# A change to a kernel

A Trainium2 kernel in raw Bass. Each change is traced through the code before it is run; then its result is given, and at the end why.

## The inputs

From the reference program:

~~~python
kernel_name = 'mk_metaformer_d1_conv_nhwc256_r4_9af472'
~~~

The reference program's inputs, by name, type and shape:

~~~text
x: float32 [2, 32, 32, 64]
L0_conv_W_prep: float32 [64, 1280]
L0_conv_b_prep: float32 [1280]
L0_conv_intrinsic: float32 [8, 15, 15, 65]
L0_conv_W_fin: float32 [256, 64]
L0_conv_b_fin: float32 [64]
L0_ffn_Wr: float32 [64, 8]
L0_ffn_br: float32 [8]
L0_ffn_ln_g: float32 [8, 64]
L0_ffn_ln_b: float32 [8, 64]
L0_ffn_W1: float32 [8, 64, 256]
L0_ffn_b1: float32 [8, 256]
L0_ffn_W2: float32 [8, 256, 64]
L0_ffn_b2: float32 [8, 64]
~~~

## The kernel

This version passes the check below. Parts that the changes do not touch are left out, as marked.

~~~python
from contextlib import ExitStack
import concourse.bass as bass
from concourse import mybir
F32 = mybir.dt.float32
F32R = mybir.dt.float32r
I32 = mybir.dt.int32
BF16 = mybir.dt.bfloat16
ALU = mybir.AluOpType
ACT = mybir.ActivationFunctionType
AX = mybir.AxisListType
P = 128
C = 64
NH, HD = 8, 32
WH = 8
WT = WH * WH
NW = 32
NPAIR = NW // 2
NG = NPAIR // 4
TOK = NW * WT
SIDE = 2 * WH - 1
NREL = SIDE * SIDE
NE, HID = 8, 256
EPS_C, EPS_T, EPS_S = 1e-6, 1e-5, 1e-5
QN, Q, K_, KM, V = range(5)
LAG = 16
KINDS = [QN, QN, KM, KM, Q, Q]
def make_plan():
    plan = [(("b1",), 3, 1)] + [(("xt", j), (0, 1, 2, 7)[j], 1) for j in range(NG)]
    def prep(c, n):
        return [(("bd", c, n), 4 + n, 1 if c else 2)]
# ... lines 31 to 89 left out
def metaformer_kernel(nc, x, W_prep, b_prep, rel, rel0, W_fin, b_fin, Wr, br, ln_g, ln_b, W1, b1,
                      W2, b2, out):
    before, at_fill, at_drain = {}, {}, {}
# ... lines 93 to 100 left out
        before[use] = (bank, open_part.pop(bank, drains[bank]))
# ... lines 102 to 104 left out
    with ExitStack() as ctx:
        sem = lambda name: ctx.enter_context(nc.semaphore(name))
        bank_filled = [sem(f"bank{b}_filled") for b in range(8)]
        bank_drained = [sem(f"bank{b}_drained") for b in range(8)]
        PS = [ctx.enter_context(nc.psum_tensor(f"PS{b}", [P, 512], F32)) for b in range(8)]
        def filled(*use):
            return bank_filled[at_fill[use][0]], at_fill[use][1]
        def drained(*use):
            return bank_drained[at_drain[use][0]], at_drain[use][1]
        base = 16640
        arena = ctx.enter_context(nc.sbuf_tensor("arena", [P, (229344 - base - 512) // 4], F32))
        cursor = [base]
        def sb(name, shape, dt=F32, at=None):
            size = 2 if dt == BF16 else 4
            for n in shape[1:]:
                size *= n
            size = -(-size // 32) * 32
            where = at if at is not None else cursor
            t = nc.alloc_sbuf_tensor_at(name, shape, dt, offset=where[0])
            where[0] += size
            return t
        XR = sb("XR", [P, NPAIR, C])
        W2s = sb("W2s", [P, 16, C])
        KT = sb("KT", [P, 2, TOK])
        XC = sb("XC", [P, TOK], F32R)
        WVH = sb("WVH", [P, 256], F32R)
        WVL = sb("WVL", [P, 256], F32R)
        WF = sb("WF", [P, 2, C])
        IDN = sb("IDN", [P, P])
        IDB = sb("IDB", [P, P], BF16)
        ONES2 = sb("ONES2", [P, 32])
        SEL = sb("SEL", [24, 4, P], BF16)
        TRI = sb("TRI", [P, NE, NE], BF16)
        BP = sb("BP", [P, 10])
# ... lines 139 to 141 left out
        LNG = sb("LNG", [P, NE])
        BRB = sb("BRB", [P, NE])
        WRs = sb("WRs", [P, NE])
        WRR = sb("WRR", [P, 2, NE], F32R)
        MV = sb("MV", [P, NPAIR, 2])
        RZ = sb("RZ", [P, 3, NG, 4])
        NHALF = sb("NHALF", [P, 32])
        BNS = sb("BNS", [P, 4, 6])
        tn_at = [cursor[0]]
        TN = sb("TN", [P, NPAIR, 4, 2, WT])
        tm_at = [cursor[0]]
        TM = sb("TM", [P, P, WT])
        bd_at = [[cursor[0]], [cursor[0] + 32768]]
        BD = [sb(f"BD{n}", [P, 2, 4, 1024]) for n in range(2)]
        region = cursor[0]
        XN = sb("XN", [P, NPAIR, 2, C], at=tm_at)
        CEN = sb("CEN", [P, P], at=tm_at)
        LNB = sb("LNB", [C, NE], at=tm_at)
        BFB = sb("BFB", [P, C], at=tm_at)
        RB = sb("RB", [NH, NREL], at=tm_at)
        EB = sb("EB", [NH, WH, SIDE, WH], at=tm_at)
        RS = sb("RS", [P, NPAIR], at=tm_at)
        VE = sb("VE", [P, NPAIR], at=tm_at)
        RA = sb("RA", [P, NPAIR], at=tm_at)
        NB = sb("NB", [P, NPAIR], at=tm_at)
        WS = sb("WS", [P, 1280], at=tm_at)
        REL = sb("REL", [P, 2, 2, NREL], at=tm_at)
        PN = sb("PN", [P, 2, WH, SIDE, WH], at=tm_at)
        W1E = sb("W1E", [C, NE * HID], at=tn_at)
        r_at = [region]
        WHI = sb("WHI", [P, 1024], F32R, at=r_at)
        WLO = sb("WLO", [P, 1024], F32R, at=r_at)
        XS = sb("XS", [P, NW, WT], F32R, at=r_at)
        ab_at = [r_at[0]]
        PM = sb("PM", [P, 2, WH, SIDE, WH], at=r_at)
        BI = sb("BI", [P, 4, WT], at=r_at)
        STG = [sb(f"STG{n}", [P, 2, 1024], at=r_at) for n in range(2)]
        late = [region]
        OR = sb("OR", [P, 8, 4, 2, HD + 1], at=late)
        ON = sb("ON", [P, 4, 2, 4, HD], at=late)
        ONT = sb("ONT", [P, 4, 2, P], at=late)
        VA = sb("VA", [P, 4, 4, 2], at=late)
        VB = sb("VB", [P, 4, 4, 2], at=late)
        RSC = sb("RSC", [P, 4, 4, 2], at=late)
        PX = sb("PX", [P, 4, NE], at=late)
        M1 = sb("M1", [P, 4], at=late)
        WARM = sb("WARM", [P, 1], at=tm_at)
        AR = sb("AR", [P, 4, NE], at=late)
        G3 = sb("G3", [P, 4, 3, NE], BF16, at=late)
        ab_at[0] = max(ab_at[0], late[0])
        SR = [sb(f"SR{n}", [P, 512], at=ab_at) for n in range(3)]
        SQ = [sb(f"SQ{n}", [P, 512], at=ab_at) for n in range(2)]
        BV = [sb(f"BV{n}", [P, NH, 2, HD + 1], at=ab_at) for n in range(3)]
        rest = [ab_at[0]]
        SSB = sb("SSB", [P, 512], at=rest)
        LG = sb("LG", [P, 4, NE], at=rest)
        PR = sb("PR", [P, 4, NE], at=rest)
        Z = sb("Z", [P, 4, C], at=rest)
        Z2 = sb("Z2", [P, 4, 2, C], at=rest)
        CG = sb("CG", [P, 4, NE, NE], at=rest)
        CE = sb("CE", [P, 4, NE, NE], BF16, at=rest)
        assert rest[0] <= 229344, rest
        W1H = sb("W1H", [P, NE * HID], F32R, at=bd_at[0])
        W1L = sb("W1L", [P, NE * HID], F32R, at=bd_at[0])
        X2 = sb("X2", [P, TOK], F32R, at=bd_at[0])
        W1R = sb("W1R", [P, 4, HID], at=bd_at[0])
        GT = sb("GT", [24, TOK], BF16, at=bd_at[0])
        HR = [sb(f"HR{n}", [P, 512], at=bd_at[1]) for n in range(4)]
        GB = [sb(f"GB{n}", [P, 512], at=bd_at[1]) for n in range(2)]
        AC = [sb(f"AC{n}", [P, 512], at=bd_at[1]) for n in range(2)]
        GM = sb("GM", [P, 512], at=bd_at[1])
        scratch = nc.dram_tensor("bias_rows", [NH, WH, SIDE * WH], F32).ap()
        x_in = [sem(f"x_in{j}") for j in range(NG)]
        wprep_in = sem("wprep_in")
        w1e_in = sem("w1e_in")
        lnb_in = sem("lnb_in")
        b1_in = sem("b1_in")
        rel_in = sem("rel_in")
        rel0_in = sem("rel0_in")
        small_in = sem("small_in")
        bias_out = sem("bias_out")
        bias_in = sem("bias_in")
        w1r_in = sem("w1r_in")
        result_out = sem("result_out")
        dve_step = sem("dve_step")
        act_step = sem("act_step")
        pool_step = sem("pool_step")
        consts_ready = sem("consts_ready")
        bd_zeroed = sem("bd_zeroed")
        bv_zeroed = sem("bv_zeroed")
        pm_ready = sem("pm_ready")
        pn_ready = sem("pn_ready")
        bias_rows = sem("bias_rows_ready")
        whi_ready = sem("whi_ready")
        wlo_ready = sem("wlo_ready")
        mv_ready = sem("mv_ready")
        rsc_ready = sem("rsc_ready")
        rz_ready = sem("rz_ready")
        wvh_ready = sem("wvh_ready")
        wvl_ready = sem("wvl_ready")
        xchi_ready = sem("xchi_ready")
        bd_in = [sem(f"bd_in{n}") for n in range(2)]
        half_zeroed = sem("half_zeroed")
        half_spread = sem("half_spread")
        rx_ready = sem("rx_ready")
        xn_ready = sem("xn_ready")
        xn2_ready = sem("xn2_ready")
        xhi_ready = sem("xhi_ready")
        sq_ready = sem("sq_ready")
        on_ready = sem("on_ready")
        wrh_ready = sem("wrh_ready")
        wrr_ready = sem("wrr_ready")
        z2_ready = sem("z2_ready")
        x2hi_ready = sem("x2hi_ready")
        arg_ready = sem("arg_ready")
        tanh_ready = sem("tanh_ready")
        g3_ready = sem("g3_ready")
        w1h_ready = sem("w1h_ready")
        w1l_ready = sem("w1l_ready")
        down_done = sem("down_done")
        gate_done = sem("gate_done")
        sq_used = sem("sq_used")
        xb_ready = sem("xb_ready")
        def moved(c):
            return bd_in[c % 2], 4 * 16 * ((c + 1) // 2)
        block = ctx.enter_context(nc.Block())
        @block.sync
        def _(sp):
            for j in range(NG):
                sp.dma_start(XR[:, 4 * j:4 * j + 4, :], x[:, 4 * j:4 * j + 4, :]).then_inc(x_in[j], 16)
            sp.dma_start(W1E[:, :].rearrange("p (e h) -> p e h", e=NE), W1).then_inc(w1e_in, 16)
            sp.dma_start(WS[0:C, :], W_prep).then_inc(wprep_in, 16)
            sp.dma_start(WS[C:P, :], W_prep).then_inc(wprep_in, 16)
            sp.dma_start(B1[:, :], b1).then_inc(b1_in, 16)
            sp.dma_start(REL[:, :, :, :], rel).then_inc(rel_in, 16)
            for dst, src in ((BP[:, :], b_prep),
                             (B2[:, :], b2), (LNG[0:C, :], ln_g), (LNG[C:P, :], ln_g),
                             (BFB[:, :], b_fin.partition_broadcast(P)),
                             (BRB[:, :], br.partition_broadcast(P)), (WRs[0:C, :], Wr), (WRs[C:P, :], Wr),
                             (WF[:, :, :], W_fin), (W2s[:, :, :], W2)):
                sp.dma_start(dst, src).then_inc(small_in, 16)
            for c in range(1, 6):
                for n in range(4):
                    sp.wait_ge(*drained("bd", c, n))
                if c == 1:
                    sp.wait_ge(bd_zeroed, 2)
                else:
                    sp.wait_ge(*filled("t", 8 * (c - 2) + 7))
                for h in range(4):
                    r = slice(HD * h, HD * h + HD)
                    sp.dma_start(BD[c % 2][r, :, h, :], STG[c % 2][r, :, :]).then_inc(bd_in[c % 2], 16)
                if c == 1:
                    sp.wait_ge(bias_rows, 1)
                    sp.dma_start(scratch, EB[:, :, :, :].rearrange("h j r c -> h j (r c)")).then_inc(bias_out, 16)
                    sp.wait_ge(bias_out, 16)
                    for g in range(2):
                        for oy in range(WH):
                            lo = (WH - 1 - oy) * WH
                            src = scratch[4 * g:4 * g + 4, :, lo:lo + WT].rearrange("h j i -> j h i")
                            r0 = g * C + oy * WH
                            sp.dma_start(BI[r0:r0 + WH, :, :], src).then_inc(bias_in, 16)
            sp.wait_ge(*filled("score", NPAIR // 2 - 1))
            for half in range(2):
                if half:
                    sp.wait_ge(w1l_ready, 4)
                for d in range(2):
                    sp.dma_start(W1R[d * C:d * C + C, :, :], W1[:, 4 * half:4 * half + 4, :]).then_inc(w1r_in, 16)
            for j in range(NG):
                sp.wait_ge(*drained("out", j))
                sp.dma_start(out[:, 4 * j:4 * j + 4, :], XR[:, 4 * j:4 * j + 4, :]).then_inc(result_out, 16)
            sp.wait_ge(result_out, 16 * NG)
        N_SMALL = 10
        NDVE = 3
        @block.gpsimd
        def _(pool):
            n = [0]
            def step(ins):
                n[0] += 1
                ins.then_inc(pool_step, 1)
                pool.wait_ge(pool_step, n[0])
            pool.dma_start(LNB[:, :], ln_b).then_inc(lnb_in, 16)
            pool.dma_start(RB[:, :], rel0).then_inc(rel0_in, 16)
            step(pool.memset(IDN[:, :], 0.0))
            pool.affine_select(out=IDN[:, :], in_=IDN[:, :], compare_op=ALU.not_equal, fill=1.0, base=0,
                               pattern=[[-1, P]], channel_multiplier=1).then_inc(consts_ready, 1)
            step(pool.memset(NHALF[:, :], -0.5))
            step(pool.memset(BD[0][:, 0, 2:4, :], 0.0))
            step(pool.memset(BD[0][:, 1, 0:2, :], 0.0))
            pool.memset(BD[0][:, 1, 2:4, :], 0.0).then_inc(bd_zeroed, 1)
            pool.wait_ge(bd_zeroed, 1)
            pool.wait_ge(whi_ready, 1)
            nc.gpsimd.tensor_tensor(WLO[:, :], WS[:, 0:V * 256], WHI[:, :].bitcast(F32),
                                    ALU.subtract).then_inc(wlo_ready, 1)
            pool.wait_ge(wlo_ready, 1)
            pool.memset(BD[1][:, :, :, :], 0.0).then_inc(bd_zeroed, 1)
            step(pool.memset(CEN[:, :], 0.0))
            step(pool.memset(CEN[0:C, 0:C], -1.0 / WT))
            step(pool.memset(CEN[C:P, C:P], -1.0 / WT))
            pool.wait_ge(consts_ready, 1)
            pool.tensor_tensor(CEN[:, :], CEN[:, :], IDN[:, :], ALU.add).then_inc(consts_ready, 1)
            pool.wait_ge(rel_in, 16)
            for ij in range(WH):
                src = REL[:, 1, :, :].rearrange("p g (r c) -> p g r c", c=SIDE)
                pool.tensor_copy(PM[:, :, ij, :, :], src[:, :, :, WH - 1 - ij:2 * WH - 1 - ij]).then_inc(pm_ready, 1)
            pool.wait_ge(small_in, 16 * N_SMALL)
            pool.wait_ge(xn_ready, NDVE)
            pool.wait_ge(xn2_ready, NG - NDVE)
            nc.gpsimd.tensor_tensor(XR[:, :, :], XR[:, :, :], BFB[:, :].unsqueeze(1).to_broadcast([P, NPAIR, C]),
                                    ALU.add).then_inc(xb_ready, 1)
            pool.wait_ge(xb_ready, 1)
            step(pool.memset(ONES2[:, :], 0.0))
            step(pool.memset(ONES2[0:C, 0:1], 1.0))
            step(pool.memset(ONES2[C:P, 1:2], 1.0))
            step(pool.memset(SEL[:, :, :], 0.0))
            sel = SEL[:, :, :].rearrange("k p (d c) -> k p d c", d=2)
            for part in range(3):
                step(pool.affine_select(out=sel, in_=sel, compare_op=ALU.not_equal, fill=1.0, base=-NE * part,
                                        pattern=[[-2, 4], [-1, 2], [0, C]], channel_multiplier=1))
            step(pool.memset(TRI[:, :, :], 1.0))
            step(pool.affine_select(out=TRI[:, :, :], in_=TRI[:, :, :], compare_op=ALU.is_gt, fill=0.0, base=0,
                                    pattern=[[1, NE], [-1, NE]], channel_multiplier=0))
            pool.tensor_copy(IDB[:, :], IDN[:, :]).then_inc(consts_ready, 1)
            pool.wait_ge(*filled("t", 31))
            pool.wait_ge(*moved(4))
            for m, v in enumerate(BV):
                if m == 2:
                    pool.wait_ge(*moved(5))
                step(pool.memset(v[:, :, :, :], 0.0))
                step(pool.memset(v[0:C, :, 0, HD:HD + 1], 1.0))
                pool.memset(v[C:P, :, 1, HD:HD + 1], 1.0).then_inc(bv_zeroed, 1)
                pool.wait_ge(bv_zeroed, m + 1)
            G = nc.gpsimd
            for t in range(NPAIR + 12):
                j, r = divmod(t - 6, 4)
                if r == 0 and 0 <= j < NG:
                    pool.wait_ge(*drained("st", j))
                    vb = VB[:, :, :, :].rearrange("p q h g -> p (q h g)")
                    step(G.tensor_scalar(vb, vb, 0.0, 1.0 / (WT - 1), ALU.max, ALU.mult))
                    step(G.tensor_scalar(vb, vb, EPS_S, None, ALU.add))
                    if j >= 1:
                        pool.wait_ge(on_ready, 4 * j)
                    G.tensor_tensor(RSC[:, :, :, :].rearrange("p q h g -> p (q h g)"), vb, NHALF[:, :],
                                    ALU.pow).then_inc(rsc_ready, 1)
                j, r = divmod(t - 12, 4)
                if r == 0 and 0 <= j < NG:
                    pool.wait_ge(mv_ready, j + 1)
                    pool.wait_ge(rsc_ready, min(j + 2, NG))
                    v, r1, r2 = MV[:, 4 * j:4 * j + 4, 1], RZ[:, 0, j, :], RZ[:, 1, j, :]
                    work = RZ[:, 2, j, :]
                    step(G.tensor_scalar(work, v, EPS_T, None, ALU.add))
                    G.tensor_tensor(r1, work, NHALF[:, 0:4], ALU.pow).then_inc(rz_ready, 1)
                    pool.wait_ge(rz_ready, 3 * j + 1)
                    step(G.tensor_tensor(work, r1, r1, ALU.mult))
                    step(G.tensor_tensor(work, work, v, ALU.mult))
                    step(G.tensor_scalar(work, work, EPS_T, None, ALU.add))
                    G.tensor_tensor(r2, work, NHALF[:, 0:4], ALU.pow).then_inc(rz_ready, 1)
                    pool.wait_ge(rz_ready, 3 * j + 2)
                    G.tensor_tensor(work, work, r2, ALU.mult).then_inc(rz_ready, 1)
                    pool.wait_ge(rz_ready, 3 * j + 3)
        @block.tensor
        def _(pe):
            def begin(*use):
                bank, count = before[use]
                if count:
                    pe.wait_ge(bank_drained[bank], count)
                return PS[bank]
            def end(ins, *use):
                ins.then_inc(bank_filled[at_fill[use][0]], 1)
            def shift_bias(experts):
                for e in experts:
                    for c in range(2):
                        m = nc.tensor.matmul(PS[3][:, 2 * e + c:2 * e + c + 1],
                                             W1E[:, e * HID + c * P:e * HID + c * P + P],
                                             LNB[:, e:e + 1], start=True, stop=True)
                return m
# ... lines 417 to 430 left out
            def centred(j):
                if j == 0:
                    pe.wait_ge(consts_ready, 2)
                ps = begin("xc", j)
                for n in range(4):
                    m = nc.tensor.matmul(ps[:, n * P:n * P + P],
                                         XN[:, 4 * j + n, :, :].rearrange("p d c -> p (d c)"), CEN[:, :],
                                         start=True, stop=True)
                end(m, "xc", j)
            def keys(g, s):
                ps = begin("k", g, s)
                end(project(ps, K_, g, XS[:, 8 * s:8 * s + 8, :]), "k", g, s)
            def project(ps, kind, g, moving):
                col = kind * 256 + g * P
                nc.tensor.matmul(ps[:, :], WHI[:, col:col + P], moving, start=True, stop=False)
                return nc.tensor.matmul(ps[:, :], WLO[:, col:col + P], moving, start=False, stop=True)
            pe.wait_ge(whi_ready, 1)
            pe.wait_ge(wlo_ready, 1)
            def prep(c, n):
                g, s = divmod(n, 2)
                half = c % 2
                if KINDS[c] == Q:
                    w0 = 16 * half + 8 * s
                    moving = XS[:, w0:w0 + 8, :]
                else:
                    moving = XS[:, 16 * s:16 * s + 16, 32 * half:32 * half + 32]
                ps = begin("bd", c, n)
                end(project(ps, KINDS[c], g, moving), "bd", c, n)
            def pattern(tile):
                c, i = divmod(tile, 8)
                table = PN if c < 2 else PM
                slot = BD[c % 2]
                if tile == 0:
                    pe.wait_ge(half_spread, 2)
                elif tile == 4:
                    for n in range(4):
                        pe.wait_ge(*drained("bd", 0, n))
                elif i == 0:
                    pe.wait_ge(*moved(c))
                ps = begin("t", tile)
                for u in range(4):
                    local = 4 * i + u
                    fy, fx = divmod(32 * (c % 2) + local, WH)
                    for g in range(2):
                        rows = table[:, g, fx, WH - 1 - fy:2 * WH - 1 - fy, :].rearrange("p a b -> p (a b)")
                        moving = slot[:, g, :, 32 * local:32 * local + 32]
                        m = nc.tensor.matmul(ps[g * C:g * C + C, u * P:u * P + P], rows, moving,
                                             start=True, stop=True)
                end(m, "t", tile)
            for n in (0, 2, 1, 3):
                if n < 2:
# ... lines 482 to 484 left out
            end(shift_bias(range(5, NE)), "b1")
            pe.wait_ge(pn_ready, 1)
            for c in range(4):
                if c == 2:
                    pe.wait_ge(pm_ready, WH)
                for i in range(8):
                    pattern(8 * c + i)
# ... lines 492 to 499 left out
            def values(t):
                ps = begin("v", t)
                nc.tensor.matmul(ps[:, 0:256], XC[:, t * P:t * P + P], WVH[:, :], start=True, stop=False)
                end(nc.tensor.matmul(ps[:, 0:256], XC[:, t * P:t * P + P], WVL[:, :], start=False, stop=True), "v", t)
# ... lines 504 to 524 left out
            def weighted(t):
                pe.wait_ge(*drained("score", t))
                pe.wait_ge(*drained("v", t))
                ps = begin("o", t)
                for h in range(4):
                    for g in range(2):
                        dst = ps[g * C:g * C + C, h * 66:h * 66 + 66]
                        m = nc.tensor.matmul(dst, SR[t % 3][:, (2 * h + g) * C:(2 * h + g) * C + C],
                                             BV[t % 3][:, 4 * g + h, :, :].rearrange("p w d -> p (w d)"),
                                             start=True, stop=True)
                end(m, "o", t)
            def squares(t):
                q = t % 4
                pe.wait_ge(sq_ready, t + 1)
                last = q == 3
                ps = begin("ss", t // 4) if last else begin("ss part", t)
                m = nc.tensor.matmul(ps[32 * q:32 * q + 32, :], ONES2[:, :], SQ[t % 2][:, :], start=True, stop=True)
                m.then_inc(bank_filled[4] if last else sq_used, 1)
            def hidden(n):
                u, r = divmod(n, 4)
                j, ep = divmod(u, 4)
                c, d = divmod(r, 2)
                col = (2 * ep + d) * HID + c * P
                ps = begin("h", n)
                nc.tensor.matmul(ps[:, :], W1H[:, col:col + P], X2[:, j * 512:j * 512 + 512], start=True, stop=False)
                end(nc.tensor.matmul(ps[:, :], W1L[:, col:col + P], X2[:, j * 512:j * 512 + 512],
                                     start=False, stop=True), "h", n)
            def down(u, c):
                ep = u % 4
                pe.wait_ge(*drained("h", 4 * u + 2 * c))
                pe.wait_ge(*drained("h", 4 * u + 2 * c + 1))
                ps = begin("e part", u) if c == 0 else PS[before[("e", u)][0]]
                for d in range(2):
                    m = nc.tensor.matmul(ps[d * C:d * C + C, :], W2s[:, 2 * (2 * ep + d) + c, :],
                                         HR[(2 * c + d) % 4][:, :], start=(c == 0), stop=(c == 1),
                                         skip_group_check=True)
                m.then_inc(down_done if c == 0 else bank_filled[before[("e", u)][0]], 1)
# ... lines 562 to 639 left out
                    elif kind == "h":
                        if a == 0:
                            pe.wait_ge(w1h_ready, NE)
                            pe.wait_ge(w1l_ready, NE)
                        if a % 16 == 0:
                            pe.wait_ge(*drained("x2", a // 16))
                        hidden(a)
                    elif kind == "e part":
                        down(a, 0)
                    elif kind == "e":
                        down(a, 1)
                    elif kind == "out":
                        pe.wait_ge(gate_done, 3 * a + 3)
                        ps = begin("out", a)
                        for q in range(4):
                            m = nc.tensor.transpose(ps[:, q * P:q * P + P], AC[a % 2][:, q * P:q * P + P], IDN[:, :])
                        end(m, "out", a)
        def weight_steps(t):
            return {9: (0, 1), 10: (2, 3), 13: (4, 5), 14: (6, 7)}.get(t, ())
        def twice(x):
            return x.unsqueeze(1).to_broadcast([P, 2, C])
        def token_order(c, dst):
            return dst if KINDS[c] == Q else dst.rearrange("p (o w) -> p w o", w=NW)
        def spread_first(engine, add, heads):
            engine.wait_ge(bd_zeroed, 1)
            engine.wait_ge(half_zeroed, 1)
            for part in range(2):
                tokens = slice(16 * part, 16 * part + 16)
                for n in (0, 2, 1, 3):
                    g, s = divmod(n, 2)
                    if part == 0:
                        engine.wait_ge(*filled("bd", 0, n))
                    for h in heads:
                        r = slice(HD * h, HD * h + HD)
                        dst = token_order(0, BD[0][r, g, h, :])[:, 16 * s:16 * s + 16, tokens]
                        last = add(dst, PS[4 + n][r, :].rearrange("p (w o) -> p w o", w=16)[:, :, tokens],
                                   BP[r, 2 * KINDS[0] + g:2 * KINDS[0] + g + 1])
                    if part:
                        last.then_inc(bank_drained[4 + n], 1)
                    elif n == 3:
                        last.then_inc(half_spread, 1)
        def stage(engine, add, c, n):
            g, s = divmod(n, 2)
            if c >= 3:
                engine.wait_ge(*moved(c - 2))
            engine.wait_ge(*filled("bd", c, n))
            bias = BP[:, 2 * KINDS[c] + g:2 * KINDS[c] + g + 1]
            if KINDS[c] == Q:
                last = add(STG[c % 2][:, g, 512 * s:512 * s + 512], PS[4 + n][:, :], bias)
            else:
                last = add(token_order(c, STG[c % 2][:, g, :])[:, 16 * s:16 * s + 16, :],
                           PS[4 + n][:, :].rearrange("p (w o) -> p w o", w=16), bias)
            last.then_inc(bank_drained[4 + n], 1)
        def move_tn(engine, copy, tile, g):
            o0 = 4 * tile
            engine.wait_ge(*filled("t", tile))
            for w in range(2):
                src = PS[tile % 4][g * C:g * C + C, :].rearrange("p (o h t w) -> p w o h t", o=4, h=4, w=2)[:, w]
                last = copy(TN[w * C:w * C + C, :, :, g, o0:o0 + 4].rearrange("p t h o -> p o h t"), src)
            last.then_inc(bank_drained[tile % 4], 1)
        @block.scalar
        def _(act):
            A = nc.scalar.activation
            def act_spread(dst, src, bias):
                return A(dst, src, ACT.Identity, bias=bias)
            act.wait_ge(x_in[0], 16)
            A(WARM[:, :], XR[:, 0, 0:1], ACT.Gelu)
            act.wait_ge(wprep_in, 32)
            A(WHI[:, :], WS[:, 0:V * 256], ACT.Copy).then_inc(whi_ready, 1)
            act.wait_ge(rx_ready, 1)
            for j in range(NDVE, NG):
                for n in range(4 * j, 4 * j + 4):
                    last = A(XN[:, n, :, :], twice(XR[:, n, :]), ACT.Identity, scale=RS[:, n:n + 1], bias=NB[:, n:n + 1])
                last.then_inc(xn2_ready, 1)
            for j in range(NG):
                act.wait_ge(*filled("xt", j))
                A(XS[:, 8 * j:8 * j + 8, :].rearrange("p w o -> p (w o)"), PS[before[("xt", j)][0]][:, :],
                  ACT.Copy).then_inc(xhi_ready, 1)
            act.wait_ge(small_in, 16 * N_SMALL)
            spread_first(act, act_spread, range(2))
            A(WVH[:, :], WS[:, V * 256:], ACT.Copy).then_inc(wvh_ready, 1)
            A(WRR[:, 0, :], WRs[:, :], ACT.Copy).then_inc(wrh_ready, 1)
            for tile in range(32):
                c, i = divmod(tile, 8)
                if c < 2:
                    move_tn(act, lambda dst, src: A(dst, src, ACT.Copy), tile, 0)
                if c == 0:
                    if i >= 4 or i % 2 == 0:
                        stage(act, act_spread, 1 + i // 4, i % 4)
                    continue
                if i % 2 == 0:
                    stage(act, act_spread, c + 2, i // 2)
                    continue
                b = 4 + (i // 2 + 2) % 4
                if c == 1:
                    j = i // 2
                    act.wait_ge(*filled("xc", j))
                    A(XC[:, 512 * j:512 * j + 512], PS[b][:, :], ACT.Copy).then_inc(xchi_ready, 1)
                elif c >= 2:
                    g, s = i % 4 // 2, 2 * (c - 2) + i // 4
                    act.wait_ge(*filled("k", g, s))
                    A(KT[:, g, 512 * s:512 * s + 512], PS[b][:, :], ACT.Identity,
                      bias=BP[:, 2 * K_ + g:2 * K_ + g + 1]).then_inc(bank_drained[b], 1)
            def hidden_act(n):
                u, r = divmod(n, 4)
                ep = u % 4
                c, d = divmod(r, 2)
                col = 2 * (2 * ep + d) + c
                act.wait_ge(*filled("h", n))
                if n >= 4:
                    u0, c0 = divmod(n // 2 - 2, 2)
                    if c0:
                        act.wait_ge(*filled("e", u0))
                    else:
                        act.wait_ge(down_done, u0 + 1)
                b = n % 3
                A(HR[n % 4][:, :], PS[b][:, :], ACT.Gelu, bias=B1P[:, col:col + 1]).then_inc(bank_drained[b], 1)
            def high_half(t):
                j, r = divmod(t - 14, 4)
                if r == 0 and 0 <= j < NG:
                    act.wait_ge(*filled("x2", j))
                    A(X2[:, 512 * j:512 * j + 512], PS[6][:, :], ACT.Copy).then_inc(x2hi_ready, 1)
            def router_tanh(t):
                j, r = divmod(t - 16, 4)
                if r == 0 and 0 <= j < NG:
                    act.wait_ge(arg_ready, j + 1)
                    A(PX[:, :, :], AR[:, :, :], ACT.Tanh).then_inc(tanh_ready, 1)
            for t in range(LAG + 4 * NG + 1):
                if t < NPAIR:
                    for tv in ([0, 1] if t == 0 else [t + 1]):
                        if tv >= NPAIR:
                            continue
                        if tv < 3:
                            act.wait_ge(bv_zeroed, tv + 1)
                        else:
                            act.wait_ge(*filled("o", tv - 3))
                        act.wait_ge(*filled("v", tv))
                        for w in range(2):
                            last = A(BV[tv % 3][w * C:w * C + C, :, w, 0:HD],
                                     PS[6][w * C:w * C + C, 0:256].rearrange("p (h d) -> p h d", h=NH), ACT.Copy)
                        last.then_inc(bank_drained[6], 1)
                        if t == 0 and tv == 0:
                            continue
# ... lines 783 to 788 left out
                if 1 <= t <= NPAIR:
# ... lines 790 to 795 left out
                    A(OR[:, a % 8, :, :, :].rearrange("p h w d -> p (h w d)"), PS[2 + a % 2][:, 0:264],
                      ACT.Copy).then_inc(bank_drained[2 + a % 2], 1)
                if 5 <= t and (t - 5) % 4 == 0 and (t - 5) // 4 < NG:
                    j = (t - 5) // 4
# ... lines 800 to 803 left out
                    act.wait_ge(*filled("ss", j))
                    A(SSB[:, :], PS[4][:, :], ACT.Copy).then_inc(bank_drained[4], 1)
                j, r = divmod(t - 10, 4)
                if r == 0 and 0 <= j < NG:
                    for half in range(2):
# ... lines 809 to 811 left out
                        for q in range(2):
                            src = PS[7 - 2 * half][:, 2 * q * P:2 * q * P + 2 * P].rearrange("p (w g o) -> p g w o", w=2, g=2)
                            last = A(ONT[:, 2 * half + q, :, :].rearrange("p g (w o) -> p g w o", w=2), src, ACT.Copy)
                        last.then_inc(bank_drained[7 - 2 * half], 1)
                for e in weight_steps(t):
                    if e % 4 == 0:
                        act.wait_ge(w1r_in, 32 * (e // 4 + 1))
                    A(W1H[:, e * HID:e * HID + HID], W1R[:, e % 4, :], ACT.Copy,
                      scale=LNG[:, e:e + 1]).then_inc(w1h_ready, 1)
                u = t - LAG
                if 0 <= u < 4 * NG:
                    if u == 0:
                        act.wait_ge(*filled("score", NPAIR - 1))
                        act.wait_ge(*drained("b1"))
                for n in range(4 * u, 4 * u + 4):
                    if n == 4 * u + 2:
                        high_half(t)
                        router_tanh(t)
                    if 0 <= u < 4 * NG:
                        hidden_act(n)
                if 1 <= u <= 4 * NG:
                    if u >= 3:
                        act.wait_ge(*drained("e", u - 3))
                    act.wait_ge(*filled("gb", u - 1))
                    A(GB[(u - 1) % 2][:, :], PS[5][:, :], ACT.Copy).then_inc(bank_drained[5], 1)
                j, r = divmod(t - 16, 4)
                if r == 0 and 0 <= j < NG:
                    act.wait_ge(*filled("gt", j))
                    A(GT[:, 512 * j:512 * j + 512], PS[6][0:24, 0:256].bitcast(BF16),
                      ACT.Copy).then_inc(bank_drained[6], 1)
        @block.vector
        def _(dve):
            n = [0]
            def step(ins):
                n[0] += 1
                ins.then_inc(dve_step, 1)
                dve.wait_ge(dve_step, n[0])
            V_ = nc.vector
            def inverse_root(y, v, work):
                step(V_.tensor_scalar(y.bitcast(I32), v.bitcast(I32), -0.5, float(0x5F3759DF), ALU.mult, ALU.add))
                for _ in range(3):
                    step(V_.scalar_tensor_tensor(out=work, in0=y, scalar=-0.5, in1=y, op0=ALU.mult, op1=ALU.mult))
                    step(V_.tensor_tensor(work, work, v, ALU.mult))
                    step(V_.scalar_tensor_tensor(out=y, in0=work, scalar=1.5, in1=y, op0=ALU.add, op1=ALU.mult))
            def moments(xin, j):
                for q in range(4):
                    last = V_.bn_stats(BNS[:, q, :], xin[:, q, :])
                step(last)
                for q in range(4):
                    last = V_.bn_aggr(MV[:, 4 * j + q, :], BNS[:, q, :])
                return last
            def normalise(dst, xin, root, j):
                for q in range(4):
                    last = V_.tensor_scalar(dst(q), xin(q), MV[:, 4 * j + q, 0:1], root(q), ALU.subtract, ALU.mult)
                return last
            V_.memset(BD[0][:, 0, 0:2, :], 0.0).then_inc(half_zeroed, 1)
            for j in range(NG):
                dve.wait_ge(x_in[j], 16)
                step(moments(XR[:, 4 * j:4 * j + 4, :], j))
            step(V_.tensor_scalar(VE[:, :], MV[:, :, 1], EPS_C, None, ALU.add))
            inverse_root(RS[:, :], VE[:, :], RA[:, :])
            V_.scalar_tensor_tensor(out=NB[:, :], in0=MV[:, :, 0], scalar=-1.0, in1=RS[:, :], op0=ALU.mult,
                                    op1=ALU.mult).then_inc(rx_ready, 1)
            for j in range(NDVE):
                normalise(lambda q: XN[:, 4 * j + q, :, :], lambda q: twice(XR[:, 4 * j + q, :]),
                          lambda q: RS[:, 4 * j + q:4 * j + q + 1], j).then_inc(xn_ready, 1)
            for j in range(NG):
                dve.wait_ge(xhi_ready, j + 1)
                lo = XS[C:P, 8 * j:8 * j + 8, :].rearrange("p w o -> p (w o)")
                b = before[("xt", j)][0]
                V_.tensor_tensor(lo, PS[b][C:P, :], lo.bitcast(F32), ALU.subtract).then_inc(bank_drained[b], 1)
            dve.wait_ge(rel_in, 16)
            for oj in range(WH):
                src = REL[:, 0, :, ::-1].rearrange("p g (y c) -> p g y c", c=SIDE)
                last = V_.tensor_copy(PN[:, :, oj, :, :], src[:, :, :, WH - 1 - oj:2 * WH - 1 - oj])
            last.then_inc(pn_ready, 1)
            def dve_spread(dst, src, bias):
                return V_.tensor_scalar(dst, src, bias, None, ALU.add)
            dve.wait_ge(small_in, 16 * N_SMALL)
            spread_first(dve, dve_spread, range(2, 4))
            dve.wait_ge(rel0_in, 16)
            for oj in range(WH):
                src = RB[:, ::-1].rearrange("p (y c) -> p y c", c=SIDE)
                last = V_.tensor_copy(EB[:, oj, :, :], src[:, :, WH - 1 - oj:2 * WH - 1 - oj])
            last.then_inc(bias_rows, 1)
            dve.wait_ge(b1_in, 16)
            dve.wait_ge(*filled("b1"))
            V_.tensor_tensor(B1P[:, :], PS[3][:, 0:16], B1[:, :], ALU.add).then_inc(bank_drained[3], 1)
            dve.wait_ge(wvh_ready, 1)
            V_.tensor_tensor(WVL[:, :], WS[:, V * 256:], WVH[:, :].bitcast(F32), ALU.subtract).then_inc(wvl_ready, 1)
            dve.wait_ge(wrh_ready, 1)
            V_.tensor_tensor(WRR[:, 1, :], WRs[:, :], WRR[:, 0, :].bitcast(F32), ALU.subtract).then_inc(wrr_ready, 1)
            for c in range(4):
                for i in range(8):
                    tile = 8 * c + i
                    if c < 2:
                        move_tn(dve, V_.tensor_copy, tile, 1)
                        if tile in (1, 3):
                            stage(dve, dve_spread, 1, tile)
                        if c == 1 and i % 2:
                            j = i // 2
                            b = 4 + (j + 2) % 4
                            dve.wait_ge(xchi_ready, j + 1)
                            lo = XC[C:P, 512 * j:512 * j + 512]
                            V_.tensor_tensor(lo, PS[b][C:P, :], lo.bitcast(F32),
                                             ALU.subtract).then_inc(bank_drained[b], 1)
                    else:
                        i0 = 4 * (tile - 16)
                        if tile == 16:
                            dve.wait_ge(xb_ready, 1)
                            dve.wait_ge(bias_in, 16 * 16)
                            dve.wait_ge(*filled("t", 15))
                            dve.wait_ge(wvl_ready, 1)
                        dve.wait_ge(*filled("t", tile))
                        bias = BI[:, :, i0:i0 + 4].rearrange("p h i -> p i h").unsqueeze(3)
                        V_.tensor_tensor(TM[:, :, i0:i0 + 4].rearrange("p (h w) i -> p i h w", h=4),
                                         PS[tile % 4][:, :].rearrange("p (i h w) -> p i h w", i=4, h=4),
                                         bias.to_broadcast([P, 4, 4, NW]), ALU.add)\
                            .then_inc(bank_drained[tile % 4], 1)
            dve.wait_ge(*drained("t", 15))
            for t in range(LAG + 4 * NG + 3):
                u = t - LAG - 2
                if 0 <= u < 4 * NG:
                    j, ep = divmod(u, 4)
                    if ep == 0 and j >= 2:
                        dve.wait_ge(*filled("out", j - 2))
                    dve.wait_ge(*drained("gb", u))
                    dve.wait_ge(*filled("e", u))
                    if u >= 2:
                        dve.wait_ge(gate_done, u - 1 - (u - 1) // 4)
                    b = 3 + u % 2
                    dst = AC[j % 2] if ep == 0 else GM
                    ins = V_.scalar_tensor_tensor(out=dst[:, :], in0=PS[b][:, :], scalar=B2[:, ep:ep + 1],
                                                  in1=GB[u % 2][:, :], op0=ALU.add, op1=ALU.mult)
                    ins.then_inc(bank_drained[b], 1)
                    if ep:
                        dve.wait_ge(*drained("e", u))
                        V_.tensor_tensor(AC[j % 2][:, :], AC[j % 2][:, :], GM[:, :], ALU.add).then_inc(gate_done, 1)
                j, r = divmod(t - LAG - 6, 4)
                if r == 0 and 0 <= j < NG:
                    y = XR[:, 4 * j:4 * j + 4, :]
                    dve.wait_ge(*filled("out", j))
                    parts = PS[6][:, :].rearrange("p (q d c) -> p q d c", q=4, d=2)
                    step(V_.tensor_tensor(y, parts[:, :, 0, :], y, ALU.add))
                    V_.tensor_tensor(y, parts[:, :, 1, :], y, ALU.add).then_inc(bank_drained[6], 1)
                if t < NPAIR:
                    if t == 0:
                        dve.wait_ge(*filled("t", 31))
                        dve.wait_ge(*moved(4))
                    if t >= 3:
                        dve.wait_ge(*filled("o", t - 3))
                        dve.wait_ge(sq_ready, t - 2)
                    dve.wait_ge(*filled("score", t))
                    dst = SR[t % 3][:, :]
                    V_.tensor_tensor(dst, PS[t % 2][:, :], TN[:, t, :, :, :].rearrange("p h g o -> p (h g o)"),
                                     ALU.add).then_inc(bank_drained[t % 2], 1)
                for e in weight_steps(t - 1):
                    dve.wait_ge(w1h_ready, e + 1)
                    cols = slice(e * HID, e * HID + HID)
                    V_.scalar_tensor_tensor(out=W1L[:, cols], in0=W1R[:, e % 4, :], scalar=LNG[:, e:e + 1],
                                            in1=W1H[:, cols].bitcast(F32), op0=ALU.mult,
                                            op1=ALU.subtract).then_inc(w1l_ready, 1)
                j, r = divmod(t - 6, 4)
                if r == 0 and 0 <= j < NG:
                    q0 = (4 * j) % 8
                    dve.wait_ge(*drained("o", 4 * j + 3))
                    sums = OR[:, q0:q0 + 4, :, :, HD].rearrange("p q h w -> p q (h w)")
# ... lines 979 to 1064 left out
def kernel(**inputs):
# ... lines 1066 to 1068 left out
    a = {k: np.asarray(v) for k, v in inputs.items()}
    rel = a["L0_conv_intrinsic"].reshape(2, 4, NREL, 1 + 2 * HD)
    arrays = {
        "x": a["x"].reshape(2, 4, WH, 2, 2, WH, C).transpose(4, 2, 5, 0, 1, 3, 6).reshape(P, NPAIR, C),
        "W_prep": a["L0_conv_W_prep"],
        "b_prep": a["L0_conv_b_prep"].reshape(10, P).T,
        "rel": rel[..., 1:].reshape(2, 4, NREL, 2, HD).transpose(1, 4, 3, 0, 2).reshape(P, 2, 2, NREL),
        "rel0": rel[..., 0].reshape(NH, NREL),
        "W_fin": a["L0_conv_W_fin"].reshape(2, P, C).transpose(1, 0, 2),
        "b_fin": a["L0_conv_b_fin"],
# ... lines 1079 to 1089 left out
    args = [nc.dram_tensor(f"in_{k}", v.shape, mybir.dt.from_np(v.dtype), kind="ExternalInput").ap()
            for k, v in arrays.items()]
    out = nc.dram_tensor("out", (P, NPAIR, C), F32, kind="ExternalOutput").ap()
    metaformer_kernel(nc, *args, out)
    r = run_bass_kernel_spmd(nc, [{f"in_{k}": v for k, v in arrays.items()}], core_ids=[0])
    y = np.asarray(r.results[0]["out"]).reshape(2, WH, WH, 2, 4, 2, C)
    return np.ascontiguousarray(y.transpose(3, 4, 1, 5, 0, 2, 6).reshape(2, 32, 32, C))
~~~

## The check

Each version is built for the chip and then run in the instruction-level simulator with its race detector on. The run must end, and the outputs must be finite and agree with the reference within bounds. A version can fail by a data race, a semaphore race, a deadlock, NaN or inf, wrong values, a read of memory that it has not written, or a refusal by the build. The simulator fills memory that was never written with NaN and refuses most reads of bytes that still belong to an earlier tile.

## Change 1, to the kernel above

~~~diff
--- before.py
+++ after.py
@@ -270,10 +270,11 @@
             for j in range(NG):
                 sp.dma_start(XR[:, 4 * j:4 * j + 4, :], x[:, 4 * j:4 * j + 4, :]).then_inc(x_in[j], 16)
             sp.dma_start(W1E[:, :].rearrange("p (e h) -> p e h", e=NE), W1).then_inc(w1e_in, 16)
+            sp.dma_start(REL[:, 0, :, :], rel[:, 0, :, :]).then_inc(rel_in, 16)
             sp.dma_start(WS[0:C, :], W_prep).then_inc(wprep_in, 16)
             sp.dma_start(WS[C:P, :], W_prep).then_inc(wprep_in, 16)
             sp.dma_start(B1[:, :], b1).then_inc(b1_in, 16)
-            sp.dma_start(REL[:, :, :, :], rel).then_inc(rel_in, 16)
+            sp.dma_start(REL[:, 1, :, :], rel[:, 1, :, :]).then_inc(rel_in, 16)
             for dst, src in ((BP[:, :], b_prep),
                              (B2[:, :], b2), (LNG[0:C, :], ln_g), (LNG[C:P, :], ln_g),
                              (BFB[:, :], b_fin.partition_broadcast(P)),
@@ -339,7 +340,7 @@
             step(pool.memset(CEN[C:P, C:P], -1.0 / WT))
             pool.wait_ge(consts_ready, 1)
             pool.tensor_tensor(CEN[:, :], CEN[:, :], IDN[:, :], ALU.add).then_inc(consts_ready, 1)
-            pool.wait_ge(rel_in, 16)
+            pool.wait_ge(rel_in, 32)
             for ij in range(WH):
                 src = REL[:, 1, :, :].rearrange("p g (r c) -> p g r c", c=SIDE)
                 pool.tensor_copy(PM[:, :, ij, :, :], src[:, :, :, WH - 1 - ij:2 * WH - 1 - ij]).then_inc(pm_ready, 1)
@@ -704,6 +705,11 @@
                 return A(dst, src, ACT.Identity, bias=bias)
             act.wait_ge(x_in[0], 16)
             A(WARM[:, :], XR[:, 0, 0:1], ACT.Gelu)
+            act.wait_ge(rel_in, 16)
+            for oj in range(WH):
+                src = REL[:, 0, :, ::-1].rearrange("p g (y c) -> p g y c", c=SIDE)
+                last = A(PN[:, :, oj, :, :], src[:, :, :, WH - 1 - oj:2 * WH - 1 - oj], ACT.Copy)
+            last.then_inc(pn_ready, 1)
             act.wait_ge(wprep_in, 32)
             A(WHI[:, :], WS[:, 0:V * 256], ACT.Copy).then_inc(whi_ready, 1)
             act.wait_ge(rx_ready, 1)
@@ -880,20 +886,10 @@
                 lo = XS[C:P, 8 * j:8 * j + 8, :].rearrange("p w o -> p (w o)")
                 b = before[("xt", j)][0]
                 V_.tensor_tensor(lo, PS[b][C:P, :], lo.bitcast(F32), ALU.subtract).then_inc(bank_drained[b], 1)
-            dve.wait_ge(rel_in, 16)
-            for oj in range(WH):
-                src = REL[:, 0, :, ::-1].rearrange("p g (y c) -> p g y c", c=SIDE)
-                last = V_.tensor_copy(PN[:, :, oj, :, :], src[:, :, :, WH - 1 - oj:2 * WH - 1 - oj])
-            last.then_inc(pn_ready, 1)
             def dve_spread(dst, src, bias):
                 return V_.tensor_scalar(dst, src, bias, None, ALU.add)
             dve.wait_ge(small_in, 16 * N_SMALL)
             spread_first(dve, dve_spread, range(2, 4))
-            dve.wait_ge(rel0_in, 16)
-            for oj in range(WH):
-                src = RB[:, ::-1].rearrange("p (y c) -> p y c", c=SIDE)
-                last = V_.tensor_copy(EB[:, oj, :, :], src[:, :, WH - 1 - oj:2 * WH - 1 - oj])
-            last.then_inc(bias_rows, 1)
             dve.wait_ge(b1_in, 16)
             dve.wait_ge(*filled("b1"))
             V_.tensor_tensor(B1P[:, :], PS[3][:, 0:16], B1[:, :], ALU.add).then_inc(bank_drained[3], 1)
@@ -908,6 +904,12 @@
                         move_tn(dve, V_.tensor_copy, tile, 1)
                         if tile in (1, 3):
                             stage(dve, dve_spread, 1, tile)
+                        if tile == 4:
+                            dve.wait_ge(rel0_in, 16)
+                            for oj in range(WH):
+                                src = RB[:, ::-1].rearrange("p (y c) -> p y c", c=SIDE)
+                                last = V_.tensor_copy(EB[:, oj, :, :], src[:, :, WH - 1 - oj:2 * WH - 1 - oj])
+                            last.then_inc(bias_rows, 1)
                         if c == 1 and i % 2:
                             j = i // 2
                             b = 4 + (j + 2) % 4
~~~

### Trace

1. The hunks in order.
 - SP: the single `REL` load becomes two. `REL[:, 0]` follows the `W1E` load, and `REL[:, 1]` stands after `B1`. Each carries `.then_inc(rel_in, 16)`.
 - Pool: the wait before the `PM` copies goes from 16 to 32.
 - ACT: after `WARM`, a new `act.wait_ge(rel_in, 16)`, eight `ACT.Copy` activations from `REL[:, 0]` into `PN`, and `pn_ready` +1.
 - DVE: the `rel_in` wait, the `PN` copies, the `rel0_in` wait and the `EB` copies with `bias_rows` leave the prologue.
 - DVE: `rel0_in`, the `EB` copies and `bias_rows` return inside the tile loop at `tile == 4`.

2. Shapes of the SP loads. `REL` is `[P, 2, 2, NREL]` with NREL = 15 * 15 = 225, so each half is `[128, 2, 225]`, a 1800-byte run per partition. The host array `"rel"` is reshaped to `(P, 2, 2, NREL)`, so `rel[:, 0, :, :]` names the matching half. The two destinations are disjoint and together fill the old bytes. The loads are well formed.

3. Semaphore `rel_in`. Before, one DMA took it from 0 to 16. Now load A (`REL[:, 0]`) and load B (`REL[:, 1]`) take it to 32. Between them SP issues `WS[0:C]`, `WS[C:P]` and `B1`, and no `sp.wait_ge` stands anywhere in that stretch. The first SP wait comes only at `drained("bd", 1, 0)`. So A and B can both be in flight. Does some wait elsewhere hold B back until A has ended? SP itself issues both with no wait, so nothing on another engine can.

4. Pool's wait. `pool.wait_ge(rel_in, 32)` needs the full count of both loads, so no mix of partial counts can satisfy it early. The eight `PM` copies read `REL[:, 1]` after all of it has landed. That reader is covered.

5. ACT's wait. `act.wait_ge(rel_in, 16)` guards reads of `REL[:, 0]`, which A writes. Which increments can meet 16? The Trainium skill, on DMA, says a transfer's increment of 16 is made by up to 16 engines that finish independently, and that two DMAs in flight on one semaphore let the later one's early completions fill the count. With 128 partitions, k is 16. For example, 12 engine increments from A and 4 from B make 16 while A's last four engines, with their partitions, are outstanding. Does a single FIFO queue close this?

6. Order on the queue. The same page says completion is not FIFO per issuing engine, and that nothing orders DMAs across the 16 engines. A was issued three DMAs earlier, which makes the bad mix less likely in time, but that is no ordering edge. No other ACT wait before the `PN` copies helps: `x_in[0]` counts only the first x load, and `wprep_in` 32 comes after the copies. So the value 16 can be met by different increments, and A's write of `REL[:, 0]` is then unordered with ACT's read.

7. Is this pattern harmless elsewhere in the printed code? `wprep_in` is awaited at 32, `small_in` at 160 for ten loads, and `bias_in` at 256 for sixteen: always the total. `x_in` is awaited one load at a time and has one semaphore per j. `w1r_in` is awaited at 32 and then 64, but SP issues the second pair only after `w1l_ready` 4, which follows the first wait. `bd_in` reaches 64 for c = 1, and its c = 3 loads follow `stage`'s `engine.wait_ge(*moved(c - 2))`. None of these has a partial wait with a later increment in flight; `rel_in` at 16 does.

8. ACT's new operands. For oj = 0 the source is columns 7:15 of the reversed table, oj = 3 takes 4:12, and oj = 7 takes 0:8. Each is `[128, 2, 15, 8]`, and `PN[:, :, oj, :, :]` has that shape. Both sides are F32 in SBUF, three free dims, with a negative inner step on the read. The instruction layout has a step per dim, and VectorE used the same pattern; the Trainium skill does not say that ScalarE treats a step's sign differently. `Copy` is a filler in every table set according to the ScalarE page, so values are the same.

9. `PN` order. ACT is strict FIFO by the skill, and the increment rides on the eighth copy, so PE's `pe.wait_ge(pn_ready, 1)` covers all eight. `PN` and `REL` have their own stretches after `WS` under `tm_at`, so the early write disturbs neither. `TM` overlays both: its first write, tile 16, waits `filled("t", 15)` for the `PN` readers and `filled("t", 16)`, which follows `pe.wait_ge(pm_ready, WH)` for Pool's reads.

10. Could the `EB` move deadlock? SP waits `bias_rows` after issuing the c = 1 copies. DVE reaches tile 4 after `move_tn` needs `filled("t", 4)`. PE's tile 4 needs `drained("bd", 0, n)`, given by `spread_first` on ACT and DVE earlier, and bank 0 released by both moves of tile 0. None of these needs SP's later work; tile 8 needs `moved(1)`, whose DMAs precede SP's `bias_rows` wait. The chain runs forward. The parts of `make_plan` left out fix the bank counts, but no bank use was moved.

11. `EB` data. `rel0_in` 16 now stands before the moved copies. The scratch store follows `bias_rows`, the `BI` loads follow `bias_out`, and DVE overwrites `TM` only after `bias_in` 256. The move is ordered.

12. Weighing. The `EB` move, the Pool wait and the `PN` operands hold up. The fault is `act.wait_ge(rel_in, 16)` with two unordered +16 loads on `rel_in`: a wait that different increments can meet. The data hazard on `REL[:, 0]` follows from that ambiguous wait, so the semaphore race ranks first. The forecast is that the check reports a semaphore race on `rel_in`. The remaining doubt is whether the detector treats same-queue DMAs as ordered.

Verdict before the run: it fails with a semaphore race (chance of passing: 12 in 100).

### Result

The version failed with a semaphore race.

~~~text
SemaphoreRace: Activation (I-1899) waits for semaphore $124 rel_in >= 16, which can be met by SP (I-146) (incremented it to 16) and also by SP (I-150) (incremented it to 32): on hardware the wait may pass after either.
~~~

## Trying a fix

Steps 5 and 6 found this: the Activation wait is `act.wait_ge(rel_in, 16)`, I-146 the `REL[:, 0]` load, and I-150, four loads later, the `REL[:, 1]` load. Each load needs its own semaphore; Pool reads only the second half, so it can wait for that alone.

~~~diff
--- before.py
+++ after.py
@@ -218,4 +218,5 @@
         b1_in = sem("b1_in")
         rel_in = sem("rel_in")
+        rel1_in = sem("rel1_in")
         rel0_in = sem("rel0_in")
         small_in = sem("small_in")
@@ -275,5 +276,5 @@
             sp.dma_start(WS[C:P, :], W_prep).then_inc(wprep_in, 16)
             sp.dma_start(B1[:, :], b1).then_inc(b1_in, 16)
-            sp.dma_start(REL[:, 1, :, :], rel[:, 1, :, :]).then_inc(rel_in, 16)
+            sp.dma_start(REL[:, 1, :, :], rel[:, 1, :, :]).then_inc(rel1_in, 16)
             for dst, src in ((BP[:, :], b_prep),
                              (B2[:, :], b2), (LNG[0:C, :], ln_g), (LNG[C:P, :], ln_g),
@@ -341,5 +342,5 @@
             pool.wait_ge(consts_ready, 1)
             pool.tensor_tensor(CEN[:, :], CEN[:, :], IDN[:, :], ALU.add).then_inc(consts_ready, 1)
-            pool.wait_ge(rel_in, 32)
+            pool.wait_ge(rel1_in, 16)
             for ij in range(WH):
                 src = REL[:, 1, :, :].rearrange("p g (r c) -> p g r c", c=SIDE)
~~~

Each semaphore now has one load and one waiter at the full 16, so no other increment can meet either wait. `TM` overwrites `REL` at tile 16 only after `pn_ready` and `pm_ready` have passed through PE, so both loads are ordered before it. The cost is one more semaphore. The remaining risk is a fault in the moved `PN` or `EB` copies that the first report hid, though their orderings hold as printed. Chance of passing: 90 in 100.

The patched version passed the check.

The run confirms the cause; the patched version was not run on a chip. The patch cures the fault: 16 on `rel_in` now means `REL[:, 0]` alone, and 16 on `rel1_in` means `REL[:, 1]`. It costs one semaphore. Separate semaphores were not strictly needed: an Activation wait for 32 would also have removed the race, but it would have waited for both halves. It adds no wait, and Pool's own wait on the `REL` loads no longer counts the half it does not read. The early `PN` copies and the moved `EB` block stay. They passed together, and neither was tested alone.

## Why change 1 failed

The deciding rule is on the Trainium skill's DMA page: a DMA's +16 comes from engines that finish independently, so two DMAs in flight on one semaphore can fill each other's count. Before the change one load made the only increment of `rel_in`, so 16 meant that all of `REL` had landed.

A chip could be harmed (not run): the DMA page reports stale reads on trn2 from a shared semaphore, and here `PN` could be built from partitions of `REL[:, 0]` that had not landed.

The trace in hindsight. Step 5 decided it, with steps 3 and 6 excluding any order between the loads.

Step 6 has one wrong count: "A was issued three DMAs earlier". Three DMAs stand between the loads, so the first is issued four earlier. The finding does not depend on it.

The doubt left in step 12, whether same-queue DMAs count as ordered, is settled: the checker does not accept queue order here. The patched version keeps the ACT `PN` copies and the moved `EB` block, so the check accepts what steps 8 to 11 cleared. Step 10 rests in part on left-out lines: the counts from `make_plan`, and what PE issues around the tile loop. The passing run, not the printed code alone, shows that the `EB` move makes no deadlock.

To carry over. When several DMAs increment the same semaphore, as after a load is split, check every wait below the total: unless something orders the later DMA after that wait, or after the completion of the DMAs that the wait counts, the partial count does not show that those have landed.
